# A change to a kernel

A Trainium2 kernel in raw Bass. Each change is traced through the code before it is run; then its result is given, and at the end why.

## The inputs

From the reference program:

~~~python
kernel_name = 'mk_hybrid_d1_jaxref_r8_a1f707'
~~~

The reference program's inputs, by name, type and shape:

~~~text
L0_attn_a_x: float32 [8, 512, 128]
L0_attn_a_Wq: float32 [128, 128]
L0_attn_a_Wk: float32 [128, 128]
L0_attn_a_Wv: float32 [128, 128]
L0_attn_a_g_scale: float32 []
L0_attn_b_Wq: float32 [128, 1024]
L0_attn_b_Wk: float32 [128, 1024]
L0_attn_b_Wv: float32 [128, 1024]
L0_attn_b_Wo: float32 [1024, 128]
L0_attn_b_rel_bias_table: float32 [32, 16]
L0_ffn_w_router: float32 [128, 8]
L0_ffn_w1: float32 [8, 128, 512]
L0_ffn_b1: float32 [8, 512]
L0_ffn_w2: float32 [8, 512, 128]
L0_ffn_b2: float32 [8, 128]
~~~

## The kernel

This version passes the check below. Parts that the changes do not touch are left out, as marked.

~~~python
import math
from contextlib import ExitStack
import numpy as np
import concourse.bass as bass
from concourse import mybir
F32 = mybir.dt.float32
F32R = mybir.dt.float32r
BF16 = mybir.dt.bfloat16
I32 = mybir.dt.int32
ALU = mybir.AluOpType
ACT = mybir.ActivationFunctionType
AX = mybir.AxisListType
P = 128
B, S, D = 8, 512, 128
TB = S // P
# ... lines 16 to 21 left out
PAIRS = HEADS // 2
# ... lines 23 to 25 left out
E_N, TOPK = 8, 2
CAP = int(1.5 * 4 * 256 * TOPK / E_N)
CT = CAP // P
N_SLOT = E_N * CAP
ROW = D + 2
# ... lines 31 to 39 left out
    made = []
    def __init__(self, sem, per, primed=True):
        self.sem, self.per, self.base = sem, per, self.BASE if primed else 0
        if primed:
            Signal.made.append(self)
    def at(self, b, k):
        return self.base + b * self.per + k
def prime(eng):
    while Signal.made:
        eng.sem_inc(Signal.made.pop().sem, Signal.BASE)
def wait(eng, signal, b, k):
    eng.wait_ge(signal.sem, signal.at(b, k))
class Chain:
    def __init__(self, eng, sem):
        self.eng, self.sem, self.n = eng, sem, 0
    def step(self, ins):
        self.n += 1
        ins.then_inc(self.sem, 1)
    def hold(self):
        self.eng.wait_ge(self.sem, self.n)
    def link(self, ins):
        self.step(ins)
        self.hold()
class NormSignals:
    def __init__(self, sem, tag):
        self.step = Signal(sem(f"ln_step_{tag}"), 2 * TB)
# ... lines 66 to 71 stand in the diff
def norm_pool(nc, pool, g, sig, buf, b):
    wait(pool, sig.var, b, 1)
    nc.gpsimd.tensor_tensor(buf["rstd"][:, :], buf["var"][:, :], g["neg_half"][:, 0:TB],
                            ALU.pow).then_inc(sig.rstd.sem, 1)
class Router:
    STATS, MOMENTS, VAR, ROWS, TURNED = TB, 2 * TB, 2 * TB + 1, 3 * TB + 1, 3 * TB + 2
    TOP, SHIFTED = TURNED + 1, TURNED + 2
    FIRST, SECOND = SHIFTED + 1, SHIFTED + 7
    CHOSEN = SHIFTED + 12
    BEFORE = CHOSEN + 1 + TB
    GATES, TOKENS = BEFORE + 3, BEFORE + 4
    OVER, PLACE = BEFORE + 5, BEFORE + 6
    SLOTS = BEFORE + 10
    def __init__(self, nc, g, sb, sem, f, x, held, xT, bufs=1):
        self.nc, self.g, self.f, self.x, self.held, self.bufs = nc, g, f, x, held, bufs
        def own(name, shape, dt=F32):
            return sb(f"{name}_r{f}", shape, dt)
        def wide(name, *lead):
            return own(name, [P, *lead, TB, E_N])
        self.stats, self.moments = own("ln_stats", [P, TB, 6]), own("ln_moments", [P, TB, 2])
        self.var, self.rstd = own("ln_vareps", [P, TB]), own("ln_r", [P, TB])
        self.rows = [own(f"rows{n}", [P, TOPK, TB, ROW]) for n in range(bufs)]
        self.xT = xT
        self.w = own("w_router", [D, E_N])
        self.shifted, self.ex, self.ex2, self.eq, self.rank, self.chosen = [
            wide(n) for n in ("shifted", "ex", "ex2", "eq", "rank", "chosen")]
        self.oh, self.prod = wide("oh", TOPK), wide("prod", TOPK)
        self.over, self.place = wide("over"), wide("place")
        self.before = own("before", [P, TB + 1, E_N])
        self.rev, self.base = own("rev", [P, E_N]), own("base", [P, E_N])
        self.token_no = own("token_no", [P, NT, 1], I32)
        self.top, self.wm, self.tot, self.rtot = [own(n, [P, TB]) for n in ("top", "wm", "tot", "rtot")]
        self.m, self.addr = own("m", [P, TOPK, TB]), own("addr", [P, TOPK, TB])
        self.slot = [own(f"slot{n}", [P, TOPK, TB], I32) for n in range(bufs)]
# ... lines 106 to 111 left out
        self.scattered = Signal(sem(f"r_scattered{f}"), 16 * TOPK * TB, primed=False)
# ... lines 113 to 115 left out
    def per_tile(self, t):
        return t.unsqueeze(2).to_broadcast([P, TB, E_N])
    def per_expert(self, t):
        return t.unsqueeze(1).to_broadcast([P, TB, E_N])
    def load(self, sp):
        sp.dma_start(self.w[:, :], self.g["w_router"]).then_inc(self.w_in, 16)
    def constants(self, pool):
        nc = self.nc
        nc.gpsimd.iota(self.rev[:, :], pattern=[[-1, E_N]], base=E_N, channel_multiplier=0,
                       allow_small_or_imprecise_dtypes=True).then_inc(self.const, 1)
        nc.gpsimd.iota(self.base[:, :], pattern=[[CAP, E_N]], base=0, channel_multiplier=0,
# ... lines 127 to 133 left out
    def norm_moments(self, dve, b):
        V = self.nc.vector
        wait(dve, self.step, b, self.STATS)
        dve.sem_inc(self.g["passed"], 1)
# ... lines 138 to 141 left out
    def norm_rows(self, dve, b):
# ... lines 143 to 145 left out
        for i in range(TB):
            self.nc.vector.tensor_scalar(self.rows[b % self.bufs][:, 0, i, 0:D], self.x_tile(b, i),
# ... lines 148 to 185 left out
    def select(self, dve, b):
        for k in range(TOPK):
            self.pick(dve, b, k)
        self.run_counts(dve, b)
    def weigh(self, dve, b):
# ... lines 191 to 195 left out
        V.tensor_tensor(self.rows[b % self.bufs][:, :, :, D], self.m[:, :, :], self.rtot[:, :].unsqueeze(1).to_broadcast([P, TOPK, TB]),
                        ALU.mult).then_inc(step.sem, 1)
        V.tensor_copy(self.rows[b % self.bufs][:, :, :, D + 1].bitcast(I32),
                      self.token_no[:, bass.ds(b * TB, TB), 0].unsqueeze(1).to_broadcast([P, TOPK, TB])).then_inc(step.sem, 1)
# ... lines 200 to 204 left out
    def address(self, dve, b):
# ... lines 206 to 209 left out
        V.tensor_tensor(self.prod[:, :, :, :], self.oh[:, :, :, :],
                        self.place[:, :, :].unsqueeze(1).to_broadcast([P, TOPK, TB, E_N]), ALU.mult).then_inc(step.sem, 1)
# ... lines 212 to 219 left out
    def turn(self, pe, b, turned, free):
        wait(pe, self.step, b, self.ROWS)
        free()
        for i in range(TB):
            last = self.nc.tensor.transpose(turned[:, i * P:(i + 1) * P], self.rows[b % self.bufs][:, 0, i, 0:D], self.g["ident"][:, :])
        last.then_inc(self.turn_ps.sem, 1)
    def logits(self, pe, b, out, free):
# ... lines 227 to 229 left out
        for i in range(TB):
            last = self.nc.tensor.matmul(out[:, i * E_N:(i + 1) * E_N], self.xT[:, i * P:(i + 1) * P], self.w[:, :],
# ... lines 232 to 247 left out
    def copy_rows(self, pool, b):
        wait(pool, self.step, b, self.ROWS)
        pool.sem_inc(self.g["passed_pool"], 1)
        self.nc.gpsimd.tensor_copy(self.rows[b % self.bufs][:, 1, :, 0:D], self.rows[b % self.bufs][:, 0, :, 0:D]).then_inc(self.copied.sem, 1)
    def scatter(self, pool, b, pieces=range(TOPK * TB)):
        wait(pool, self.copied, b, 1)
        wait(pool, self.step, b, self.SLOTS)
        pool.sem_inc(self.g["passed_pool"], 1)
        for piece in pieces:
            k, t = piece // TB, piece % TB
            self.nc.gpsimd.indirect_dma_start(
                self.g["slots"][self.f], bass.IndirectOffsetOnAxis(ap=self.slot[b % self.bufs][:, k, t:t + 1], axis=0),
                self.rows[b % self.bufs][:, k, t, :], None, bounds_check=N_SLOT - 1, oob_is_err=False).then_inc(self.scattered.sem, 16)
    def landed(self, pool, b):
        wait(pool, self.scattered, b, 16 * TOPK * TB)
        pool.sem_inc(self.rows_free.sem, 1)
def attention_a(nc, g, sem, block):
    ctx = ExitStack()
    with ctx:
        def sb(name, shape, dt=F32):
            return ctx.enter_context(nc.sbuf_tensor(name, shape, dt))
        def ps(name, cols):
            return ctx.enter_context(nc.psum_tensor(name, [P, cols], F32))
# ... lines 271 to 302 left out
        o_ps = ps("o_ps", S)
# ... lines 304 to 308 left out
        blank_rows, bias_rows, onehot, table = g["blank"], g["rows"], g["onehot_sb"], g["table_sb"]
        cleared, slots_clear, x_stored = sem("cleared"), sem("slots_clear"), sem("x_stored")
        gs_in, gs_step = sem("gs_in"), sem("gs_step")
        clear_a = sem("clear_a")
        xT_ps = Signal(sem("xT_ps_a"), 1)
        xT_ready = Signal(sem("xT_ready_a"), 1)
        qk_ps = Signal(sem("qk_ps"), 1)
        v_ps = Signal(sem("v_ps"), 1)
        sq_ready = Signal(sem("sq_ready"), 1)
        v_staged = Signal(sem("v_staged"), 1)
        v_ready = Signal(sem("v_ready"), GROUPS)
        n_step = Signal(sem("n_step"), 5 + 3 * NEWTON)
        unit_ready = Signal(sem("unit_ready"), 1)
        qkT_ps = Signal(sem("qkT_ps"), 1)
        hi_ready = Signal(sem("hi_ready"), 1)
        rest_ready = Signal(sem("rest_ready"), 1)
        parts_out = Signal(sem("parts_out"), 16 * 8)
        stacks_in = [Signal(sem(f"stacks_in{i}"), 16 * 2) for i in range(GROUPS)]
        NCH = 32
        AT_PE, SQUARE_AT = [3, 5, 7, 17], 9
        ROUTE_MORE = dict(turn=23, logits=25, exps=28, counts=31)
        ROUTE_LAST = dict(turn=13, logits=15, exps=18, counts=25)
        s_ready = Signal(sem("s_ready"), NCH)
        p_ready = Signal(sem("p_ready"), NCH)
        av_done = Signal(sem("av_done"), 8)
        o_copied = Signal(sem("o_copied"), 4)
# ... lines 335 to 340 stand in the diff
            sp.sem_inc(g["passed_sp"], 1)
            sp.dma_start(g["x_mid"].rearrange("(b t p) d -> b p t d", b=B, p=P)[bass.ds(b, 1), :, :, :].rearrange("o p t d -> (o p) t d"),
                         x_res[:, bass.ds(b * TB, TB), :]).then_inc(x_stored, 16)
        @block.sync
        def _(sp):
            x_all = g["x"].rearrange("b (t p) d -> p (b t) d", p=P)
            sp.dma_start(x_res[:, 0:TB, :], x_all[:, 0:TB, :]).then_inc(x_first, 16)
            for n, name in enumerate(("a_Wq", "a_Wk", "a_Wv")):
                sp.dma_start(w_raw[:, n, :], g[name]).then_inc(w_in, 16)
            sp.dma_start(gs[:, :], g["g_scale"].to_broadcast([P, 1])).then_inc(gs_in, 16)
            prime(sp)
            sp.dma_start(table[:, :], g["rel_table"]).then_inc(table_in, 16)
            sp.dma_start(onehot[:, :], g["onehot"]).then_inc(table_in, 16)
            sp.dma_start(x_res[:, TB:NT, :], x_all[:, TB:NT, :]).then_inc(x_rest, 16)
            sp.dma_start(g["e_b1"][:, :, :], g["b1"].rearrange("e (c p) -> p e c", p=P),
                         allow_slow_non_contiguous=True).then_inc(e_in, 16)
            sp.dma_start(g["e_b2"][:, :, :], g["b2"].rearrange("e d -> (e d)").unsqueeze(0).to_broadcast([P, E_N * D])
                         .rearrange("p (e d) -> p e d", d=D)).then_inc(e_in, 16)
            def parts_to_dram(b):
                for own, ready in enumerate((hi_ready, rest_ready)):
                    wait(sp, ready, b, 1)
                    sp.sem_inc(g["passed_sp"], 1)
                    for other in range(2):
                        sp.dma_start(q_dram[:, other, own].rearrange("h d t -> h d t"), parts[:, own, 0, :].bitcast(F32)).then_inc(parts_out.sem, 16)
                        if b >= 1:
                            sp.dma_start(k_dram[:, own, other].rearrange("h d t -> h d t"), parts[:, own, 1, :].bitcast(F32)).then_inc(parts_out.sem, 16)
                wait(sp, parts_out, b, 16 * 8)
                sp.sem_inc(g["passed_sp"], 1)
            def stacks(b):
                if b >= 2:
                    wait(sp, s_ready, b - 2, NCH)
                    sp.sem_inc(g["passed_sp"], 1)
# ... lines 373 to 376 left out
            def spread_bias():
                sp.wait_ge(table_sb, 2)
                sp.sem_inc(g["passed_sp"], 1)
                sp.dma_start(g["bias_skew"][:, 0:COPIES, :],
                             g["rows"][:, :].unsqueeze(1).to_broadcast([HEADS, COPIES, REL])).then_inc(cleared, 16)
# ... lines 382 to 387 left out
            def batch(b, before):
                for grp in range(GROUPS):
                    wait(sp, stacks_in[grp], b, 16 * 2)
                    sp.sem_inc(g["passed_sp"], 1)
# ... lines 392 to 411 left out
        @block.gpsimd
        def _(pool):
            ident, upper = g["ident"], g["upper"]
            ch = Chain(pool, const_step)
            ch.step(nc.gpsimd.memset(ident[:, :], 0.0))
            ch.step(nc.gpsimd.memset(g["ones"][:, :], 1.0))
            ch.link(nc.gpsimd.memset(upper[:, :], 1.0))
            ch.step(nc.gpsimd.affine_select(out=ident[:, :], in_=ident[:, :], compare_op=ALU.not_equal,
# ... lines 420 to 425 left out
            nc.gpsimd.iota(blank_rows[:, :, ROW - 1:ROW].bitcast(I32), pattern=[[0, CT], [0, 1]],
# ... lines 427 to 439 left out
            def batch(b, before):
# ... lines 441 to 443 left out
                for grp in range(GROUPS):
                    wait(pool, av_done, b, 2 * grp + 2)
                    pool.sem_inc(g["passed_pool"], 1)
                    move_v(grp)
                    if b >= 2:
                        r.scatter(pool, b - 2, range(2 * grp, 2 * grp + 2))
# ... lines 450 to 452 left out
                    r.landed(pool, b - 2)
            inverse_std(0, TB, 1)
            r.constants(pool)
            wait(pool, v_staged, 0, 1)
            for grp in range(GROUPS):
                move_v(grp)
            inverse_std(TB, NT, 2)
            batch(0, False)
            pool.wait_ge(slots_clear, 16 * B)
            for b in range(1, B - 1):
                batch(b, True)
            def scatter_after(b, groups_done, part):
                wait(pool, av_done, B - 1, groups_done)
                pool.sem_inc(g["passed_pool"], 1)
                r.scatter(pool, b, range(2 * part, 2 * part + 2))
            r.inverse_std(pool, B - 2)
            scatter_after(B - 3, 1, 0)
            r.copy_rows(pool, B - 2)
            scatter_after(B - 3, 3, 1)
            scatter_after(B - 3, 4, 2)
            scatter_after(B - 3, 5, 3)
            r.landed(pool, B - 3)
            scatter_after(B - 2, 6, 0)
            scatter_after(B - 2, 7, 1)
            scatter_after(B - 2, 8, 2)
            r.inverse_std(pool, B - 1)
# ... lines 479 to 485 stand in the diff
            act.wait_ge(w_ps, 1)
            nc.scalar.activation(w3[:, :], t_ps[:, 0:3 * D], ACT.Copy).then_inc(w_ready, 1)
            act.wait_ge(gs_step, 2)
            def square(b):
                wait(act, qk_ps, b, 1)
                nc.scalar.activation(squares[:, :], aux_ps[:, :], ACT.Square).then_inc(sq_ready.sem, 1)
            def attend(b, before, more):
                at = ROUTE_MORE if more else ROUTE_LAST
                for c in range(NCH):
                    q = c // 4
                    wait(act, s_ready, b, c + 1)
                    if c % 4 == 0:
                        if q >= 2:
                            wait(act, av_done, b, q - 1)
                        elif before:
                            wait(act, av_done, b, q - 1)
                    pair = 2 * (c % 2)
                    nc.scalar.activation(probs[q % 2][:, c % 4 // 2, pair:pair + 2, :].rearrange("p h t -> p (h t)"), score_ps[c % 2][:, :], ACT.Exp,
                                         bias=gbound[:, :]).then_inc(p_ready.sem, 1)
                    if more and c == SQUARE_AT:
                        square(b + 1)
                    if before and c == at["exps"]:
                        r.exps(act, b - 1)
            def bias_table():
                act.wait_ge(table_ps, 1)
                for q in range(2):
                    nc.scalar.activation(bias_rows[:, q * S:(q + 1) * S], score_ps[1][0:HEADS, q * S:(q + 1) * S],
                                         ACT.Copy, scale=-1.0).then_inc(table_sb, 1)
            def first_k_parts():
                for own, ready in enumerate((hi_ready, rest_ready)):
                    wait(act, ready, 0, 1)
                    act.sem_inc(g["passed_act"], 1)
# ... lines 518 to 527 left out
        @block.vector
        def _(dve):
# ... lines 530 to 534 left out
            def prepare(b, stage):
# ... lines 536 to 551 left out
                elif stage == 3:
# ... lines 553 to 573 left out
                    nc.vector.tensor_tensor(qk_unit[:, :, :].rearrange("p t (n d) -> p (t n) d", d=DA),
                                            aux_ps[:, :].rearrange("p (n d) -> p n d", d=DA),
                                            inv_norms[:, :].unsqueeze(2).to_broadcast([P, TB * 2 * HEADS, DA]),
# ... lines 577 to 593 left out
            def take(b, grp):
                wait(dve, av_done, b, 2 * grp + 2)
                nc.vector.tensor_copy(o_sb[:, :], o_ps[:, :]).then_inc(o_copied.sem, 1)
            def finish(b, grp):
# ... lines 598 to 601 left out
                nc.vector.tensor_tensor(o_norm[:, :, :, :], o_t[:, :, :, 0:DA],
                                        inv_sum[:, :, :].unsqueeze(3).to_broadcast([P, TB, 4, DA]),
# ... lines 604 to 608 left out
            turned, logits = aux_ps[:, 0:S], aux_ps[:, S:S + TB * E_N].rearrange("p (t e) -> p t e", e=E_N)
            counts = aux_ps[:, S + TB * E_N:S + 2 * TB * E_N].rearrange("p (t e) -> p t e", e=E_N)
# ... lines 611 to 680 left out
        @block.tensor
        def _(pe):
            pe.wait_ge(g["consts_ready"], 1)
            pe.wait_ge(w_in, 48)
            for n in range(3):
                last = nc.tensor.transpose(t_ps[:, n * P:(n + 1) * P], w_raw[:, n, :], g["ident"][:, :])
            last.then_inc(w_ps, 1)
            pe.wait_ge(w_ready, 1)
            def prepare(b, stage):
                if stage == 0:
# ... lines 691 to 694 left out
                    for i in range(TB):
                        last = nc.tensor.transpose(aux_ps[:, i * P:(i + 1) * P], xn[:, i, :], g["ident"][:, :])
# ... lines 697 to 713 left out
                else:
                    wait(pe, unit_ready, b, 1)
                    for n in range(2):
                        for i in range(TB):
                            last = nc.tensor.transpose(aux_ps[:, n * S + i * P:n * S + (i + 1) * P],
                                                       qk_unit[:, i, n * D:(n + 1) * D], g["ident"][:, :])
# ... lines 720 to 735 left out
            def values(b, q, n):
# ... lines 737 to 742 left out
                for hh in range(4):
                    last = nc.tensor.matmul(o_ps[hh * VW:(hh + 1) * VW, :],
# ... lines 745 to 750 left out
            def to_tokens(b, grp):
# ... lines 752 to 756 left out
                for i in range(TB):
                    last = nc.tensor.transpose(t_ps[:, i * P:(i + 1) * P], o_sb[:, i * P:(i + 1) * P],
                                               g["ident"][:, :])
                last.then_inc(oT_ps.sem, 1)
            turned, logits = aux_ps[:, 0:S], aux_ps[:, S:S + TB * E_N]
            counts = aux_ps[:, S + TB * E_N:S + 2 * TB * E_N]
# ... lines 763 to 787 left out
                for q in range(2):
                    last = nc.tensor.matmul(score_ps[1][0:HEADS, q * S:(q + 1) * S], table[:, :],
                                            onehot[:, q * S:(q + 1) * S], start=True, stop=True)
                last.then_inc(table_ps, 1)
            for stage in (0, 2, 1):
                prepare(0, stage)
            bias_table()
            prepare(0, 3)
            attend(0, False, True)
            for b in range(1, B - 1):
                attend(b, True, True)
            attend(B - 1, True, False)
            for n in range(2):
                values(B - 1, 7, n)
            to_tokens(B - 1, GROUPS - 1)
            r.turn(pe, B - 1, turned, lambda: None)
            r.logits(pe, B - 1, logits, lambda: None)
            r.counts(pe, B - 1, counts, lambda: None)
        def before_rows(sp):
            wb = g["wb"]
            for name in ("wv", "wq", "wk"):
                sp.dma_start(wb[name][:, :], g["b_W" + name[1]]).then_inc(wb["loaded"], 16)
            sp.dma_start(wb["wo"][:, :, :], g["b_Wo"].rearrange("(n p) d -> p n d", p=P)).then_inc(wb["loaded"], 16)
            store_rows(sp, B - 1)
            sp.wait_ge(cleared, 16 * (1 + 2 * B))
            sp.wait_ge(x_stored, 16 * B)
# ... lines 814 to 820 stand in the diff
        def sb(name, shape, dt=F32):
            return ctx.enter_context(nc.sbuf_tensor(f"{name}_f{f}", shape, dt))
        def ps(name, cols):
            return ctx.enter_context(nc.psum_tensor(f"{name}_f{f}", [P, cols], F32))
        two = range(2)
        w1, w2 = weights or (sb("w1", [D, E_N, HID]), sb("w2", [P, E_N, HC, D]))
        loaded = [sem(f"e_loaded{f}_{e}") for e in range(E_N)]
        rows = sb("rows", [P, E_N, CT, ROW])
        rT = [sb(f"rT{n}", [D, CAP]) for n in two]
        hT = [sb(f"hT{n}", [P, HC, CAP]) for n in two]
        o_b = [sb(f"o_b{n}", [P, CT, D]) for n in two]
        o_g = sb("o_g", [P, E_N, CT, D])
        T_ps = ps("T", S)
        H_ps = [ps(f"H{n}", S) for n in range(HC)]
        O_ps = [ps(f"O{n}", S) for n in two]
        rT_ps, rT_ready = sem(f"rT_ps{f}"), sem(f"rT_ready{f}")
        h_ps, h_ready = sem(f"h_ps{f}"), sem(f"h_ready{f}")
        o_ps, ob_ready, og_ready = (sem(f"{n}{f}") for n in ("o_ps", "ob_ready", "og_ready"))
        ways = len(targets)
        sent = [sem(f"e_sent{f}_{n}") for n in range(ways)]
        there = 16 * 3
        b1, b2 = g["e_b1"], g["e_b2"]
        @block.sync
        def _(sp):
            if f == 1:
                before["bias_read"](sp)
            for e in range(E_N):
                sp.dma_start(w1[:, e, :], g["w1"][e]).then_inc(loaded[e], 16)
                sp.dma_start(w2[:, e, :, :], g["w2"][e].rearrange("(c p) d -> p c d", p=P)).then_inc(loaded[e], 16)
            before["rows"](sp)
            src = g["slots"][f].rearrange("(e c p) w -> e p c w", e=E_N, p=P)
            for e in range(E_N):
                sp.dma_start(rows[:, e, :, :], src[e]).then_inc(loaded[e], 16)
            if f == 0:
                wb = g["wb"]
                flat = g["bias_skew"].rearrange("h c r -> h (c r)")
                step = P // COPIES
                for n in range(step):
                    low = P - 1 - n
                    part = flat[:, low:low + COPIES * (REL - step)].rearrange("h (p r) -> p h r", r=REL - step)[:, :, 0:WREL]
                    sp.dma_start(wb["bias"][n:P:step, :, :], part).then_inc(wb["loaded"], 16)
        @block.tensor
        def _(pe):
            def turn(e):
                pe.wait_ge(loaded[e], there)
                if e >= 1:
                    pe.wait_ge(rT_ready, e)
                for c in range(CT):
                    last = nc.tensor.transpose(T_ps[:, c * P:(c + 1) * P], rows[:, e, c, 0:D], g["ident"][:, :])
                last.then_inc(rT_ps, 1)
            def hidden(e):
                pe.wait_ge(rT_ready, e + 1)
                for m in range(HC):
                    if e >= 1:
# ... lines 875 to 880 stand in the diff
                if e + 1 < E_N:
                    turn(e + 1)
                pe.wait_ge(h_ready, (e + 1) * HC)
                if e >= 2:
                    pe.wait_ge(ob_ready, e - 1)
                for c in range(CT):
                    for m in range(HC):
                        last = nc.tensor.matmul(O_ps[e % 2][:, c * D:(c + 1) * D], hT[e % 2][:, m, c * P:(c + 1) * P],
                                                w2[:, e, m, :], start=(m == 0), stop=(m == HC - 1))
                last.then_inc(o_ps, 1)
                if e + 1 < E_N:
                    hidden(e + 1)
        @block.scalar
        def _(act):
            for e in range(E_N):
                act.wait_ge(rT_ps, e + 1)
                if e >= 2:
                    act.wait_ge(h_ps, (e - 1) * HC)
                nc.scalar.activation(rT[e % 2][:, :], T_ps[:, 0:CAP], ACT.Copy).then_inc(rT_ready, 1)
                if e >= 2:
                    act.wait_ge(o_ps, e - 1)
                for m in range(HC):
                    act.wait_ge(h_ps, e * HC + m + 1)
                    nc.scalar.activation(hT[e % 2][:, m, :], H_ps[m][:, 0:CAP], ACT.Relu,
                                         bias=b1[:, e, m:m + 1]).then_inc(h_ready, 1)
        @block.vector
        def _(dve):
            for e in range(E_N):
                dve.wait_ge(o_ps, e + 1)
                if e >= 2:
                    dve.wait_ge(og_ready, e - 1)
                nc.vector.tensor_tensor(o_b[e % 2][:, :, :], O_ps[e % 2][:, 0:CT * D].rearrange("p (c d) -> p c d", d=D),
                                        b2[:, e, :].unsqueeze(1).to_broadcast([P, CT, D]), ALU.add).then_inc(ob_ready, 1)
                dve.wait_ge(loaded[e], there)
                dve.wait_ge(ob_ready, e + 1)
                nc.vector.tensor_tensor(o_g[:, e, :, :], o_b[e % 2][:, :, :],
                                        rows[:, e, :, D:D + 1].to_broadcast([P, CT, D]), ALU.mult).then_inc(og_ready, 1)
        @block.gpsimd
        def _(pool):
            for e in range(E_N):
                pool.wait_ge(og_ready, e + 1)
                if e >= ways:
                    pool.wait_ge(sent[e % ways], 16 * CT * (e // ways))
                for c in range(CT):
                    nc.gpsimd.indirect_dma_start(targets[e % ways], bass.IndirectOffsetOnAxis(ap=rows[:, e, c, ROW - 1:ROW].bitcast(I32), axis=0),
                                                 o_g[:, e, c, :], None, bounds_check=N_TOK - 1, oob_is_err=False,
                                                 compute_op=ALU.add).then_inc(sent[e % ways], 16)
            for n in range(ways):
                pool.wait_ge(sent[n], 16 * CT * E_N // ways)
        return sent
def attention_b(nc, g, sem, block, sent):
    ctx = ExitStack()
    with ctx:
        def sb(name, shape, dt=F32):
            return ctx.enter_context(nc.sbuf_tensor(name, shape, dt))
        def ps(name, cols):
            return ctx.enter_context(nc.psum_tensor(name, [P, cols], F32))
        two = range(2)
        HELD, RING, BLK = 3, 3, 32
        STRIPS = P // BLK
        WIDTH = TB + TB // 2
        ln = NormSignals(sem, "b")
        lnb = norm_buffers(sb, "b")
        x_ring = sb("x_ring", [P, HELD * TB, D])
        xn = sb("xn_b", [P, TB, D])
        xT = sb("xT_b", [D, S])
        wq, wk, wv, wo, bias = (g["wb"][name] for name in ("wq", "wk", "wv", "wo", "bias"))
        v = sb("v_b", [P, TB, HEADS * DH])
        qT = [sb(f"qT{n}", [P, S]) for n in two]
        kT = [sb(f"kT{n}", [P, S]) for n in two]
        tile = [[sb(f"tile{m}{s}", [P, S]) for s in two] for m in range(RING)]
        inv_pad = [sb(f"inv_pad{n}", [P, 32]) for n in two]
        inv_turned = [sb(f"inv_turned{n}", [P, 32]) for n in two]
        low = [sb(f"low{n}", [P, 2, TB]) for n in two]
        sums = [sb(f"sums{n}", [P, 2, TB]) for n in two]
        inv_row = [sb(f"inv_row{n}", [P, S]) for n in two]
        pT = [sb(f"pT{n}", [P, TB, TB // 2, P]) for n in two]
        blocks = [sb(f"blocks{n}", [P, STRIPS, TB, WIDTH, BLK]) for n in two]
        crossed = [sb(f"crossed{n}", [P, STRIPS, TB, WIDTH, BLK]) for n in two]
        ctxT = sb("ctxT", [P, PAIRS, S])
        s_ps = [[ps(f"s_ps{m}{s}", S) for s in two] for m in two]
        p_ps = ps("p_ps", S)
        r_ps = ps("r_ps", S)
# ... lines 964 to 969 stand in the diff
        r = Router(nc, g, sb, sem, 1, x_ring, HELD, xn[:, :, :].rearrange("p t d -> p (t d)"))
        xT_ps, xT_ready = Signal(sem("xT_ps_b"), 1), Signal(sem("xT_ready_b"), 1)
        v_ps, v_ready = Signal(sem("v_ps_b"), 2 * TB), Signal(sem("v_ready_b"), 2 * TB)
        qk_ps, qk_ready = Signal(sem("qk_ps_b"), 2 * PAIRS), Signal(sem("qk_ready_b"), 2 * PAIRS)
        s_ready = Signal(sem("s_ready_b"), NS)
        low_ready = Signal(sem("low_ready"), 2 * NS)
        p_ready = Signal(sem("p_ready_b"), 2 * NS)
        pT_ps, pT_ready = Signal(sem("pT_ps"), NS // 2), Signal(sem("pT_ready"), NS // 2)
        blocked = Signal(sem("blocked"), PAIRS * WIDTH)
        crossed_in = [sem(f"crossed_in{n}") for n in two]
        SPLIT = STRIPS // 2
        CROSS, CROSS_SW = 16 * STRIPS * SPLIT, 16 * STRIPS * (STRIPS - SPLIT)
        crossed_sw = [sem(f"crossed_sw{n}") for n in two]
        av_done = Signal(sem("av_done_b"), PAIRS)
        pad_clear = sem("pad_clear")
        inv_ready, inv_done = Signal(sem("inv_ready"), PAIRS), Signal(sem("inv_done"), PAIRS)
        inv_out = Signal(sem("inv_out"), 64 * PAIRS, primed=False)
        inv_in = [sem(f"inv_in{n}") for n in two]
        ctx_ready = Signal(sem("ctx_ready"), PAIRS)
        y_tile = sem("y_tile")
        y_done, res_done = Signal(sem("y_done_b"), 1), Signal(sem("res_done_b"), 1)
        ND = NS // 2
        LEAD, FIRST, LAST = -3, 4, 20
        X_AT = (-3, 0)
        V_AT = {(-3, 1): 0, (-1, 0): 1, (-1, 1): 2, (1, 0): 3, (3, 0): 4, (5, 0): 5, (7, 0): 6, (9, 0): 7}
        V_AT_FIRST = {(1, 0): 0, (1, 1): 1, (3, 0): 2, (3, 1): 3, (5, 0): 4, (7, 0): 5, (9, 0): 6, (11, 0): 7}
# ... lines 996 to 1003 left out
        turned, logits, counts = r_ps[:, :], r_ps[:, 0:TB * E_N], r_ps[:, TB * E_N:2 * TB * E_N]
        def tiles(t):
            return t.rearrange("p (t e) -> p t e", e=E_N)
        ROUTE = dict(stats=20, rows=22, turn=(23, 1), copy=23, logits=(25, 1), shift=25,
# ... lines 1008 to 1015 left out
        def await_crossing(eng, b, n, done):
            times = (b * PAIRS + n) // 2 + done
            eng.wait_ge(crossed_in[n % 2], CROSS * times)
            eng.wait_ge(crossed_sw[n % 2], CROSS_SW * times)
# ... lines 1020 to 1029 left out
        def store_out(sp, b):
            wait(sp, res_done, b, 1)
            sp.sem_inc(g["passed_sp"], 1)
            sp.dma_start(g["out"].rearrange("b (t p) d -> b p t d", p=P)[bass.ds(b, 1), :, :, :].rearrange("o p t d -> (o p) t d"),
                         x_tiles(b)).then_inc(x_out, 16)
        @block.sync
        def _(sp):
            prime(sp)
            x_mid, y_odd = (g[n].rearrange("(t p) d -> p t d", p=P) for n in ("x_mid", "y_odd"))
            def load_x(b):
                if b >= HELD:
                    wait(sp, r.step, b - HELD, r.ROWS)
                    sp.wait_ge(x_out, 16 * (b - HELD + 1))
                    sp.sem_inc(g["passed_sp"], 1)
                sp.dma_start(x_tiles(b), x_mid[:, b * TB:(b + 1) * TB, :]).then_inc(x_in[b % HELD], 16)
            def load_y(b):
                if b >= 1:
                    wait(sp, xT_ps, b - 1, 1)
                    sp.sem_inc(g["passed_sp"], 1)
                sp.dma_start(xn[:, :, :], y_odd[:, b * TB:(b + 1) * TB, :]).then_inc(y_in, 16)
            sp.wait_ge(sent[0], 16 * CT * E_N // 2)
            load_x(0)
            sp.wait_ge(sent[1], 16 * CT * E_N // 2)
# ... lines 1053 to 1056 left out
            def cross(b, n):
                wait(sp, blocked, b, WIDTH * (n + 1))
                since(sp, av_done, b, n - 1)
                sp.sem_inc(g["passed_sp"], 1)
# ... lines 1061 to 1063 left out
            def inverse_rows(b, n):
                wait(sp, inv_done, b, n + 1)
                sp.sem_inc(g["passed_sp"], 1)
# ... lines 1067 to 1072 left out
                sp.sem_inc(g["passed_sp"], 1)
                since(sp, ctx_ready, b, n - 1)
                sp.sem_inc(g["passed_sp"], 1)
                for s in two:
                    sp.dma_start(inv_row[n % 2][own(s), :],
                                 row[s].rearrange("t p -> (t p)").unsqueeze(0).to_broadcast([DH, S])).then_inc(inv_in[n % 2], 16)
# ... lines 1079 to 1095 left out
        @block.gpsimd
        def _(pool):
            for n in two:
                nc.gpsimd.memset(inv_pad[n][:, :], 0.0).then_inc(pad_clear, 1)
            def cross(b, n):
                wait(pool, blocked, b, WIDTH * (n + 1))
                since(pool, av_done, b, n - 1)
                pool.sem_inc(g["passed_pool"], 1)
# ... lines 1104 to 1106 left out
            def batch(b, before, more):
                for n in range(1, PAIRS):
                    cross(b, n)
                    if b >= 2 and n == 1:
                        r.scatter(pool, b - 2, PIECES[3])
                        r.landed(pool, b - 2)
                    if before and n == 1:
                        r.inverse_std(pool, b - 1)
                    if before and n == 2:
                        r.copy_rows(pool, b - 1)
                    if more and n == 3:
                        norm_pool(nc, pool, g, ln, lnb, b + 1)
                    if before and more and n >= 6:
                        r.scatter(pool, b - 1, PIECES[n - 6])
                if more:
                    cross(b + 1, 0)
                    if before:
                        r.scatter(pool, b - 1, PIECES[2])
                elif before:
                    r.scatter(pool, b - 1)
                    r.landed(pool, b - 1)
            norm_pool(nc, pool, g, ln, lnb, 0)
            r.constants(pool)
            cross(0, 0)
            batch(0, False, True)
            for b in range(1, B - 1):
                batch(b, True, True)
# ... lines 1134 to 1144 stand in the diff
                for i in range(TB):
                    last = nc.tensor.transpose(m_ps[:, i * P:(i + 1) * P], xn[:, i, :], g["ident"][:, :])
                last.then_inc(xT_ps.sem, 1)
            def make_v(b, m):
                if b == 0:
                    wait(pe, qk_ready, b, (3, 3, 5, 5, 7, 9, 11, 13)[m])
                    wait(pe, v_ready, b, m)
                elif m == 0:
                    wait(pe, xT_ready, b, 1)
                else:
                    wait(pe, qk_ready, b, {3: 3, 4: 5, 5: 7, 6: 9, 7: 11}.get(m, 1))
                    wait(pe, v_ready, b, m)
                i, half = m % TB, m // TB
                nc.tensor.matmul(m_ps[:, :], xT[:, i * P:(i + 1) * P], wv[:, half * S:(half + 1) * S],
                                 start=True, stop=True).then_inc(v_ps.sem, 1)
            def project(b, n, part):
                if part == 0:
                    if b == 0 and n == 0:
                        wait(pe, xT_ready, b, 1)
                    wait(pe, v_ready, b, (0, 0, 2, 4, 5, 6, 7, 8)[n] if b == 0 else (1, 3, 4, 5, 6, 7, 8, 8)[n])
                    since(pe, qk_ready, b, 2 * n - 1)
                else:
                    since(pe, qk_ready, b, 2 * n)
                    if n == 0 and b >= 2:
                        wait(pe, r.step, b - 2, r.PLACE)
                    if n == 3 and b >= 1:
# ... lines 1171 to 1184 left out
            def turn(b, k):
                wait(pe, p_ready, b, 2 * k + 1)
                since(pe, pT_ready, b, k // 2)
                for kt in range(TB):
                    last = nc.tensor.transpose(p_ps[:, kt * P:(kt + 1) * P],
                                               tile[(b * NS + k) % RING][0][:, kt * P:(kt + 1) * P], g["ident"][:, :])
                last.then_inc(pT_ps.sem, 1)
            def values(b, n):
# ... lines 1193 to 1198 left out
                for kt in range(TB):
                    last = nc.tensor.matmul(o_ps[own(1), :], v[:, kt, (h + 1) * DH:(h + 2) * DH], strips(n, kt)[:, 0:TB, :, :],
                                            start=(kt == 0), stop=(kt == TB - 1), skip_group_check=True)
                    odd = kt // 2
                    for c in (2 * (kt % 2), 2 * (kt % 2) + 1):
                        part = pT[n % 2][:, c, :, :] if odd else strips(n, c)[:, TB:WIDTH, :, :]
                        last = nc.tensor.matmul(alternate(o_ps, odd), v[:, c, h * DH:(h + 1) * DH], part,
# ... lines 1206 to 1274 left out
        @block.scalar
        def _(act):
# ... lines 1277 to 1343 left out
        @block.vector
        def _(dve):
# ... lines 1346 to 1353 left out
            def norm_moments(b):
                wait(dve, ln.step, b, TB)
                dve.sem_inc(g["passed"], 1)
# ... lines 1357 to 1360 left out
            def norm_rows(b):
# ... lines 1362 to 1365 left out
                for i in range(TB):
                    nc.vector.tensor_scalar(xn[:, i, :], x_tiles(b)[:, i, :], lnb["moments"][:, i, 0:1],
                                            lnb["rstd"][:, i:i + 1], ALU.subtract, ALU.mult).then_inc(ln.ready.sem, 1)
# ... lines 1369 to 1374 left out
            def lowest(b, k, s):
# ... lines 1376 to 1380 left out
                dve.sem_inc(g["passed"], 1)
# ... lines 1382 to 1385 left out
            def block(b, k):
# ... lines 1387 to 1399 left out
            def finish(b, n):
# ... lines 1401 to 1404 left out
                nc.vector.tensor_tensor(ctxT[:, n, :], o_ps[:, :], inv_row[n % 2][:, :], ALU.mult).then_inc(ctx_ready.sem, 1)
# ... lines 1406 to 1415 left out
            def routing(b, d):
# ... lines 1417 to 1420 left out
                if d == ROUTE["rows"]:
# ... lines 1422 to 1427 left out
                if d == ROUTE["pick"]:
                    for k in range(TOPK):
# ... lines 1430 to 1437 left out
            def step(b, s, more, routed=None):
# ... lines 1439 to 1442 left out
                for part in two:
# ... lines 1444 to 1447 left out
                    for e, d in at:
                        if 0 <= d - 1 < ND:
                            block(e, 2 * (d - 1) + part)
# ... lines 1451 to 1462 left out
                        norm_rows(b + 1)
                if routed is not None:
                    routing(routed, s + ND)
            dve.wait_ge(pad_clear, 2)
            whole(0)
            norm_stats(0)
            norm_moments(0)
            norm_rows(0)
            dve.wait_ge(g["wb"]["loaded"], 16 * (4 + P // COPIES))
            dve.wait_ge(r.const, 4)
            for d in range(LEAD, FIRST):
                step(0, d, False)
            for d in range(FIRST, LAST):
                step(0, d, True)
            for b in range(1, B - 1):
                for d in range(FIRST, LAST):
                    step(b, d, True, b - 1)
            for d in range(FIRST, LAST):
                step(B - 1, d, False, B - 2)
            for d in R_STEPS:
                routing(B - 1, d)
        def bias_read(sp):
            wait(sp, low_ready, B - 1, 2 * NS)
            sp.sem_inc(g["passed_sp"], 1)
        def before_rows(sp):
            store_out(sp, B - 1)
# ... lines 1489 to 1495 stand in the diff
        def sem(name):
            return ctx.enter_context(nc.semaphore(name))
        def sb(name, shape, dt=F32):
            return ctx.enter_context(nc.sbuf_tensor(name, shape, dt))
        g["ident"] = sb("ident", [P, P])
        g["ones"] = sb("ones_sq", [P, P])
        g["upper"] = sb("upper", [P, P])
        g["neg_half"] = sb("neg_half", [P, NT])
        g["e_b1"] = sb("e_b1", [P, E_N, HC])
        g["e_b2"] = sb("e_b2", [P, E_N, D])
        g["scratch"] = sb("const_flag", [P, 1])
        g["consts_ready"] = sem("consts_ready")
        g["passed"] = sem("passed")
        g["passed_sp"] = sem("passed_sp")
        g["passed_pool"] = sem("passed_pool")
        g["passed_act"] = sem("passed_act")
        g["bias_skew"] = nc.dram_tensor("bias_skew", (HEADS, COPIES + 1, REL), F32, kind="Internal").ap()
        g["q_parts"] = nc.dram_tensor("q_parts", (HEADS, 2, 2, DA, S), F32, kind="Internal").ap()
        g["k_parts"] = nc.dram_tensor("k_parts", (HEADS, 2, 2, DA, S), F32, kind="Internal").ap()
        g["inv_rows"] = nc.dram_tensor("inv_rows", (PAIRS, 2, TB, P), F32, kind="Internal").ap()
        g["slots"] = [nc.dram_tensor(f"slots{f}", (N_SLOT, ROW), F32, kind="Internal").ap() for f in range(2)]
        g["x_mid"] = nc.dram_tensor("x_mid", (N_TOK, D), F32, kind="Internal").ap()
        g["y_odd"] = nc.dram_tensor("y_odd", (N_TOK, D), F32, kind="Internal").ap()
        block = ctx.enter_context(nc.Block())
        with ExitStack() as late:
            def hold(name, shape, side="right"):
                return late.enter_context(nc.sbuf_tensor(name, shape, F32, side=side))
            g["wb"] = dict(wq=hold("wq", [D, HEADS * DH]), wk=hold("wk", [D, HEADS * DH]), wv=hold("wv", [D, HEADS * DH]),
                           wo=hold("wo", [P, PAIRS, D]), loaded=sem("wb_in"))
            with ExitStack() as first:
                weights = [first.enter_context(nc.sbuf_tensor(name, shape, F32, side="right"))
                           for name, shape in (("w1_f0", [D, E_N, HID]), ("w2_f0", [P, E_N, HC, D]))]
                with ExitStack() as early:
                    g["x_res"] = early.enter_context(nc.sbuf_tensor("x_res", [P, NT, D], F32))
                    g["blank"] = early.enter_context(nc.sbuf_tensor("blank_rows", [P, CT, ROW], F32))
# ... lines 1531 to 1537 stand in the diff
        experts(nc, g, sem, block, 1, [g["out"].rearrange("b s d -> (b s) d")], None, before)
def bucket_onehot():
    rel = np.arange(-(S - 1), REL - (S - 1))
    n, exact = BUCKETS // 2, BUCKETS // 4
    dist = np.abs(rel)
    far = np.log(np.maximum(dist, 1).astype(np.float32) / np.float32(exact)) / np.float32(math.log(128 / exact)) * np.float32(n - exact)
    far = np.where(dist < exact, 0, far).astype(np.int32) + exact
    bucket = (rel > 0) * n + np.where(dist < exact, dist, np.minimum(far, n - 1))
    return (np.arange(BUCKETS)[:, None] == bucket[None, :]).astype(np.float32)
_INS = {"x": "L0_attn_a_x", "a_Wq": "L0_attn_a_Wq", "a_Wk": "L0_attn_a_Wk", "a_Wv": "L0_attn_a_Wv",
        "g_scale": "L0_attn_a_g_scale", "b_Wq": "L0_attn_b_Wq", "b_Wk": "L0_attn_b_Wk", "b_Wv": "L0_attn_b_Wv",
        "b_Wo": "L0_attn_b_Wo", "rel_table": "L0_attn_b_rel_bias_table", "w_router": "L0_ffn_w_router",
        "w1": "L0_ffn_w1", "b1": "L0_ffn_b1", "w2": "L0_ffn_w2", "b2": "L0_ffn_b2"}
def kernel(**inputs):
    import numpy as _np
    import concourse.bacc as _bacc
    from concourse.bass_utils import run_bass_kernel_spmd as _run
    nc = _bacc.Bacc("TRN2", target_bir_lowering=False, num_devices=1)
    arrays, g = {}, {}
    for short, name in _INS.items():
        a = _np.ascontiguousarray(inputs[name])
        if short == "g_scale":
            a = a.reshape(1, 1)
        arrays[f"in_{short}"] = a
        g[short] = nc.dram_tensor(f"in_{short}", a.shape, mybir.dt.from_np(a.dtype), kind="ExternalInput").ap()
    arrays["in_onehot"] = bucket_onehot()
# ... lines 1564 to 1568 left out
~~~

## The check

Each version is built for the chip and then run in the instruction-level simulator with its race detector on. The run must end, and the outputs must be finite and agree with the reference within bounds. A version can fail by a data race, a semaphore race, a deadlock, NaN or inf, wrong values, a read of memory that it has not written, or a refusal by the build. The simulator fills memory that was never written with NaN and refuses most reads of bytes that still belong to an earlier tile.

## Change 1, to the kernel above

~~~diff
--- before.py
+++ after.py
@@ -66,6 +66,9 @@
         self.var = Signal(sem(f"ln_var_{tag}"), 1)
         self.rstd = Signal(sem(f"ln_rstd_{tag}"), 1)
         self.ready = Signal(sem(f"xn_ready_{tag}"), TB)
+def keep_busy(nc, g, out, times):
+    for _ in range(times):
+        nc.tensor.matmul(out, g["ident"][:, :], g["ident"][:, :].unsqueeze(1).to_broadcast([P, TB, P]), start=True, stop=True)
 def norm_buffers(sb, tag):
     return dict(stats=sb(f"ln_stats_{tag}", [P, TB, 6]), moments=sb(f"ln_moments_{tag}", [P, TB, 2]),
                 var=sb(f"ln_vareps_{tag}", [P, TB]), rstd=sb(f"ln_r_{tag}", [P, TB]))
@@ -335,6 +338,7 @@
         oT_ps = Signal(sem("oT_ps"), 4)
         on_step = Signal(sem("on_step"), 8)
         res_done = Signal(sem("res_done_a"), 4)
+        half_sent = sem("half_sent_a")
         q_dram, k_dram = g["q_parts"], g["k_parts"]
         def store_rows(sp, b):
             wait(sp, res_done, b, GROUPS)
@@ -479,7 +483,9 @@
             scatter_after(B - 2, 8, 3)
             r.copy_rows(pool, B - 1)
             r.landed(pool, B - 2)
-            r.scatter(pool, B - 1)
+            r.scatter(pool, B - 1, range(0, TB))
+            pool.sem_inc(half_sent, 1)
+            r.scatter(pool, B - 1, range(TB, TOPK * TB))
             r.landed(pool, B - 1)
         @block.scalar
         def _(act):
@@ -814,7 +820,9 @@
             sp.wait_ge(e_in, 32)
             wait(sp, r.scattered, B - 1, r.scattered.per)
             sp.sem_inc(g["passed_sp"], 1)
-        return before_rows
+        def ready(pe):
+            pe.wait_ge(half_sent, 1)
+        return dict(rows=before_rows, ready=ready)
 def experts(nc, g, sem, block, f, targets, weights, before):
     ctx = ExitStack()
     with ctx:
@@ -875,6 +883,8 @@
                         pe.wait_ge(h_ready, (e - 1) * HC + m + 1)
                     nc.tensor.matmul(H_ps[m][:, 0:CAP], w1[:, e, m * P:(m + 1) * P], rT[e % 2][:, :],
                                      start=True, stop=True).then_inc(h_ps, 1)
+            before["ready"](pe)
+            keep_busy(nc, g, O_ps[1][:, :], 4)
             turn(0)
             hidden(0)
             for e in range(E_N):
@@ -964,6 +974,7 @@
         o_ps = ps("o_psb", S)
         m_ps = ps("m_ps", S)
         NS = PAIRS * TB
+        half_sent = sem("half_sent_b")
         x_in = [sem(f"x_in{n}") for n in range(HELD)]
         x_out, y_in = sem("x_out"), sem("y_in")
         x_whole = Signal(sem("x_whole"), 1)
@@ -1134,11 +1145,15 @@
             batch(B - 1, True, False)
             r.inverse_std(pool, B - 1)
             r.copy_rows(pool, B - 1)
-            r.scatter(pool, B - 1)
+            r.scatter(pool, B - 1, range(0, TB))
+            pool.sem_inc(half_sent, 1)
+            r.scatter(pool, B - 1, range(TB, TOPK * TB))
             r.landed(pool, B - 1)
         @block.tensor
         def _(pe):
             pe.wait_ge(g["wb"]["loaded"], 16 * (4 + P // COPIES))
+            pe.wait_ge(sent[1], 16 * CT * E_N // 2)
+            keep_busy(nc, g, o_ps[:, :], 4)
             def rows_T(b):
                 wait(pe, ln.ready, b, TB)
                 since(pe, qk_ready, b, 0)
@@ -1489,7 +1504,9 @@
             sp.wait_ge(x_out, 16 * B)
             wait(sp, r.scattered, B - 1, r.scattered.per)
             sp.sem_inc(g["passed_sp"], 1)
-        return dict(bias_read=bias_read, rows=before_rows)
+        def ready(pe):
+            pe.wait_ge(half_sent, 1)
+        return dict(bias_read=bias_read, rows=before_rows, ready=ready)
 def build(nc, g):
     ctx = ExitStack()
     with ctx:
@@ -1531,7 +1548,7 @@
                     g["rows"] = early.enter_context(nc.sbuf_tensor("bias_rows", [HEADS, REL], F32))
                     g["onehot_sb"] = early.enter_context(nc.sbuf_tensor("bucket_onehot", [BUCKETS, REL], F32))
                     g["table_sb"] = early.enter_context(nc.sbuf_tensor("bias_table", [BUCKETS, HEADS], F32))
-                    before = dict(rows=attention_a(nc, g, sem, block))
+                    before = attention_a(nc, g, sem, block)
                 g["wb"]["bias"] = hold("bias", [P, HEADS, WREL], "left")
                 sent = experts(nc, g, sem, block, 0, [g["x_mid"], g["y_odd"]], weights, before)
             before = attention_b(nc, g, sem, block, sent)
~~~

### Trace

1. Hunks in order.
 - `keep_busy`: a module function that issues `times` matmuls of `ident` by `ident` broadcast to `[P, TB, P]` into `out`.
 - `attention_a`: new semaphore `half_sent_a`.
 - Pool, end of `attention_a`: `r.scatter(pool, B - 1)` becomes pieces 0..3, an increment of `half_sent`, then pieces 4..7.
 - Return of `attention_a`: a dict with `rows` and `ready`.
 - `experts`, tensor queue: `before["ready"](pe)`, then four matmuls into `O_ps[1]`, ahead of `turn(0)`; this happens for f=0 and f=1.
 - `attention_b`: semaphore `half_sent_b`, the same scatter split, a wait on `sent[1]` and four matmuls into `o_ps` at the start of the tensor queue, and `ready` in the returned dict.
 - `build`: `before = attention_a(...)` without the `dict(rows=...)` wrapper.

2. Operands. `g["ident"][:, :]` is [128,128] F32. `unsqueeze(1).to_broadcast([P, TB, P])` gives [128,4,128] with TB = 512/128 = 4, so 512 moving columns. The output `[P, S]` is 512 fp32 = 2048 bytes, exactly one bank. The Trainium skill's PSUM page allows 512 output columns in one bank. Does a 2-D output against a 3-D moving operand fit? `values` already pairs `o_ps[own(1), :]` with `strips(n, kt)[:, 0:TB, :, :]`, whose free dimensions are also several. A step of 0 in a later free dimension is only an element step on a read; dim 0 still steps one row. Both operands are F32, in SBUF, starting at partition 0. The operands are legal.

3. Contents of `ident`. Pool writes it in `attention_a` by memset and `affine_select`. The tensor queue starts with `pe.wait_ge(g["consts_ready"], 1)`, and all new matmuls come later on that queue. `ident` is allocated in the outer `ctx` of `build`, so it outlives `early`, `first` and `late`. No unwritten read, and the product is 0s and 1s.

4. Names. In `attention_a`, `half_sent` is assigned before the Pool closure and before `ready`. In `attention_b` it is assigned after `NS`, before its closures. `before["ready"]` exists in both returned dicts. `before["bias_read"]` is taken only for `f == 1`, where `attention_b` supplies it. With the old wrapper gone, `before["rows"]` for f=0 is the function `before_rows`. In `attention_b`, `o_ps` is the PSUM tensor `ps("o_psb", S)`; in `experts` the name `o_ps` is a semaphore, but the call uses `O_ps[1]`. Each name resolves to what is needed.

5. Scatter split. `pieces` was `range(8)`. Now `range(0, 4)` is k=0, t=0..3, and `range(4, 8)` is k=1, t=0..3. The eight DMAs go out in the same order, each adding 16 to `scattered`: 128 in total, as `landed` wants with `16 * TOPK * TB` = 128. The second call repeats two waits on `copied` and `SLOTS` that have already passed. It adds one to `passed_pool`, which no printed line waits for. The count closes.

6. Value of `half_sent`. It is a plain semaphore, not a `Signal`, so `prime` adds nothing: 0, then 1 once. `pe.wait_ge(half_sent, 1)` can be met only by that one increment. Could the increment run ahead of the waits it stands for? The Trainium skill's PSUM page warns that a sequencer increment does not say that earlier engine work on its queue has completed. Here nothing relies on completion of the Pool DMAs: the matmuls read neither `rows` nor `slots`. What matters is the DVE work, and Pool has waited for that with `wait(pool, self.step, b, self.SLOTS)`, followed by a sequencer increment of `passed_pool`. The order DVE → Pool → PE holds.

7. PSUM in `experts`, f=0. `O_ps[1]` reuses a bank of `attention_a`; the exact bank depends on left-out allocations. Formerly the first PE write came after `loaded[0]` = 48, which needed the slots load after `scattered`. Does any reader of an old bank remain when `half_sent_a` is 1? The last PE work of `attention_a` is `to_tokens(B - 1, ...)`, `r.turn`, `r.logits`, `r.counts`. `finish` must read `t_ps` before x, then `ROWS`, can exist. `turned` and `logits` are consumed before choices exist, and `counts` before places and slot numbers. `SLOTS` = BEFORE + 10 is the last router step, past `GATES`, `TOKENS`, `OVER` and `PLACE`. The ACT exps on scores are ahead of `av_done`, which feeds `take`. Hence the PSUM readers in every bank lie upstream of SLOTS of batch 7. The tail of the DVE queue is left out; the printed router order gives no PSUM consumer behind SLOTS.

8. PSUM in `experts`, f=1. `attention_b` allocates `s_ps` four banks, `p_ps`, `r_ps`, `o_ps`, `m_ps`: banks 0..7. `experts` allocates T, HC banks of H, then O0 and O1. With HC = 4, O1 is bank 6, the old `o_ps`. Its reader is `tensor_tensor(ctxT[:, n, :], o_ps[:, :], ...)`, which increments `ctx_ready`; the output projection, residual, router rows and SLOTS of batch 7 all follow. Were HC 2, O1 would be bank 4, `p_ps`, whose copies to `pT` precede the same chain. `half_sent_b` covers either case.

9. PSUM at the start of `attention_b`. PE waits `sent[1] >= 16 * CT * E_N // 2`; CAP = int(1.5*4*256*2/8) = 384, CT = 3, so 192. Targets are two, so `sent[1]` takes e = 1, 3, 5, 7: 4 × 3 × 16 = 192, the full total; a partial mix of DMAs cannot meet it. The last piece, e=7, needs `og_ready` 8, hence `ob_ready` 8, hence the read of `O_ps[1]` at e=7. The e=6 read of `O_ps[0]` and all the ACT reads of H and T precede that. The new write to bank 6 has no concurrent reader.

10. Written bits. Could the dummy bits spoil a later sum? In `experts`, every O group begins with `start=(m == 0)`, which overwrites; column groups run one after another, so clearing the bank's bits hurts no open sum. Trips: e=0 uses O0, e=1 is the first real use of O1, e=7 the last. DVE reads O1 first after `o_ps >= 2`, whose increment comes from a later matmul; the tensor-engine page says matmuls complete in program order. In `attention_b`, `values` begins the upper half with `start=(kt == 0)`. The start flags of the `alternate` matmuls are left out. Those matmuls already meet bits set by the previous pair of heads at n = 1..7, and an earlier expert matmul set bits before n = 0, so set bits are not a new state. The dummies close with `stop=True` and leave no group open.

11. Deadlock. For PE in `experts` 0: `half_sent_a` needs `copied` and SLOTS of batch 7, which need only PE work already issued ahead of the wait. Pool passes `r.landed(pool, B - 2)` on its own DMAs. PE in `attention_b` waits for the adds of `experts` 0, which need PE work earlier on its queue, and Pool in `experts` 0 waits for nothing from `attention_b`. For f=1 the chain repeats that of f=0. No cycle.

12. Space. No SBUF or PSUM is allocated. Two semaphores are added; the printed ones with allowance for the left-out ones come to under the 256 on the core, of which some are reserved.

13. Weighing. The riskiest access is the early write to `O_ps[1]` before the slot rows load, since the old guard is bypassed. It is closed by `wait(pool, self.step, b, self.SLOTS)` ahead of `pool.sem_inc(half_sent, 1)`. The write to `o_ps` is closed by the full count of 192 on `sent[1]`. The remaining doubt lies in left-out lines only; the forecast is a pass.

Verdict before the run: it passes the check (chance of passing: 90 in 100).

### Result

The version passed the check. It also gave the right result on a Trainium2 chip.

## Why change 1 passed

A near version failed with a semaphore race:

~~~text
SemaphoreRace: PE (I-4785) waits for semaphore $116 r_scattered0 >= 960, which can be met by Pool (I-789) (incremented it to 784), Pool (I-792) (incremented it to 800), Pool (I-800) (incremented it to 816), Pool (I-803) (incremented it to 832), Pool (I-811) (incremented it to 848), Pool (I-814) (incremented it to 864), Pool (I-824) (incremented it to 880), Pool (I-827) (incremented it to 896), Pool (I-838) (incremented it to 912), Pool (I-841) (incremented it to 928), Pool (I-844) (incremented it to 944), Pool (I-847) (incremented it to 960) and also by Pool (I-789) (incremented it to 784), Pool (I-792) (incremented it to 800), Pool (I-800) (incremented it to 816), Pool (I-803) (incremented  [cut]
~~~

From that version to this one:

~~~diff
--- before.py
+++ after.py
@@ -339,4 +339,5 @@
         on_step = Signal(sem("on_step"), 8)
         res_done = Signal(sem("res_done_a"), 4)
+        half_sent = sem("half_sent_a")
         q_dram, k_dram = g["q_parts"], g["k_parts"]
         def store_rows(sp, b):
@@ -483,5 +484,7 @@
             r.copy_rows(pool, B - 1)
             r.landed(pool, B - 2)
-            r.scatter(pool, B - 1)
+            r.scatter(pool, B - 1, range(0, TB))
+            pool.sem_inc(half_sent, 1)
+            r.scatter(pool, B - 1, range(TB, TOPK * TB))
             r.landed(pool, B - 1)
         @block.scalar
@@ -819,6 +822,5 @@
             sp.sem_inc(g["passed_sp"], 1)
         def ready(pe):
-            wait(pe, r.scattered, B - 1, 16 * TB)
-            pe.sem_inc(g["passed_pe"], 1)
+            pe.wait_ge(half_sent, 1)
         return dict(rows=before_rows, ready=ready)
 def experts(nc, g, sem, block, f, targets, weights, before):
@@ -973,4 +975,5 @@
         m_ps = ps("m_ps", S)
         NS = PAIRS * TB
+        half_sent = sem("half_sent_b")
         x_in = [sem(f"x_in{n}") for n in range(HELD)]
         x_out, y_in = sem("x_out"), sem("y_in")
@@ -1143,5 +1146,7 @@
             r.inverse_std(pool, B - 1)
             r.copy_rows(pool, B - 1)
-            r.scatter(pool, B - 1)
+            r.scatter(pool, B - 1, range(0, TB))
+            pool.sem_inc(half_sent, 1)
+            r.scatter(pool, B - 1, range(TB, TOPK * TB))
             r.landed(pool, B - 1)
         @block.tensor
@@ -1501,6 +1506,5 @@
             sp.sem_inc(g["passed_sp"], 1)
         def ready(pe):
-            wait(pe, r.scattered, B - 1, 16 * TB)
-            pe.sem_inc(g["passed_pe"], 1)
+            pe.wait_ge(half_sent, 1)
         return dict(bias_read=bias_read, rows=before_rows, ready=ready)
 def build(nc, g):
@@ -1523,5 +1527,4 @@
         g["passed_pool"] = sem("passed_pool")
         g["passed_act"] = sem("passed_act")
-        g["passed_pe"] = sem("passed_pe")
         g["bias_skew"] = nc.dram_tensor("bias_skew", (HEADS, COPIES + 1, REL), F32, kind="Internal").ap()
         g["q_parts"] = nc.dram_tensor("q_parts", (HEADS, 2, 2, DA, S), F32, kind="Internal").ap()
~~~

The easiest place to break was the signal that releases the tensor queue before the slot scatters of batch 7 have landed. The near version used `wait(pe, r.scattered, B - 1, 16 * TB)`. With `primed=False` and 128 per batch that is 7 * 128 + 64 = 960, and the full count is 1024. `r.landed(pool, B - 2)` holds Pool until 896, but then `r.scatter(pool, B - 1)` puts eight DMAs in flight on `r_scattered0`, and any four completions' worth of increments reach 960. The message names exactly that wait, "r_scattered0 >= 960", as met by one set of Pool increments "and also by" another. Its second list is cut, so which late DMAs stand in it is likely, not shown.

The rule is from the message, and the Trainium skill's DMA page agrees: with DMAs in flight together on one semaphore, and not ordered among themselves, an intermediate value does not tell which have landed.

Here `pe.wait_ge(half_sent, 1)` can be met only by the single `pool.sem_inc(half_sent, 1)`. It signals issue, not landing, and that suffices: `keep_busy` reads only `ident` and writes `O_ps[1]`, whose old readers lie ahead of `wait(pool, self.step, b, self.SLOTS)`. Real rows are still guarded by `pe.wait_ge(loaded[e], there)`, and SP waits for the full `r.scattered.per`. `sent[1]` is also awaited at its full count, 192.

The trace in hindsight. The forecast was right. Step 6 decided it: one increment for `half_sent`, and no reliance on the DMAs having landed. Step 9 applied the full-count rule to `sent[1]`, and steps 7 and 8 closed the early bank write. Step 7 rested partly on the left-out DVE tail, step 8 on the unprinted HC and on the allocator's order, step 10 on the left-out start flags, and step 12 on unprinted semaphores. The pass settles those doubts for the simulator; the correct chip result is a separate observation. The trace never weighed a partial wait on `scattered`, the choice this version avoids.

To carry over. When an engine is released part-way through a group of DMAs sharing one semaphore, check that it waits for the full count, for a count whose uncounted increments are each ordered after the wait or after the counted increments, or on a separate semaphore with one ordered increment. For the last, if the increment does not follow a wait for the landing, check that the released work needs only issue order and not landed data.
